# Two-layer typed graph network over destination-ordered edges with scan aggregation

A Trainium2 kernel in raw Bass, and a series of changes to it. Each change is traced through the code, then its result is given.

The kernel runs 98 chunks of 512 edge pairs through two message-passing layers over 3125 nodes, held as 25 tiles of 125 partitions. The vector engine first finds each node's last edge: it and ScalarE count `keys` into `full_rows`, the Pool queue gathers one 256-entry row of `dst` per node into `found_all`, and a second count gives `end`. TensorE projects the nodes into four rotating `bank` buffers, ScalarE copies them into `H`, and the SP queue stores two of its quarters to `d_h24`, from which `gather0` fetches source rows into the eight slots of `ring`. Later stages mask edge features, scan along edges, store to `d_run0` and `d_run1` and normalise. Explicit semaphores order the engines; `then` makes the vector engine wait for its own last instruction through `s_vec`.

## The inputs

The reference program's inputs, by name, type and shape:

~~~text
x: float32 [3125, 64]
src: int32 [100000]
dst: int32 [100000]
edge_attr_16: float32 [100000, 16]
edge_attr_32: float32 [100000, 32]
edge_type_3: int32 [100000]
node_type_2: int32 [3125]
L0_gnn_W1: float32 [2, 64, 64]
L0_gnn_b1: float32 [2, 64]
L0_gnn_W2: float32 [2, 64, 64]
L0_gnn_b2: float32 [2, 64]
L0_gnn_W3: float32 [2, 64, 64]
L0_gnn_b3: float32 [2, 64]
L0_gnn_W4: float32 [2, 64, 64]
L0_gnn_b4: float32 [2, 64]
L0_gnn_W5: float32 [3, 16, 64]
L0_gnn_b5: float32 [3, 64]
L1_gnn_We: float32 [32, 64]
L1_gnn_be: float32 [64]
L1_gnn_Wm: float32 [64, 64]
L1_gnn_bm: float32 [64]
~~~

## The kernel

This version passes the check below. Parts that the changes do not touch are left out, as marked.

~~~python
import concourse.bass as bass
from concourse import mybir
from contextlib import ExitStack
N_NODES = 3125
N_EDGES = 100000
C = 64
F0, F1 = 16, 32
T_EDGE = 3
P = 128
NP = 125
NT = N_NODES // NP
CH = 512
TILES = CH // P
CHUNKS = 2 * -(-N_EDGES // (4 * CH))
HALF = CHUNKS * CH
EP = 2 * HALF
ROW = 256
ROWS = EP // ROW
PER_P = EP // P
CUT_ROW = 2 * (HALF - 1)
DUMP = EP
EPS = 1e-7
LN_EPS = 1e-5
GROUPS = 5
BOUNDS = (0, 6, 12, 18, 23, 25)
BATCH = 4
NT_DVE = 8
RING = 8
AHEAD = 6
ZEROS = 28
ZEROS_EARLY = 7
ZEROS_NEXT = 11
FIRST = 6 * NP
WHOLE = NP // 16 * 16
BIG = 1e30
EACH = CHUNKS // 2
PAIRS = EACH
SPLIT = 2
KT = (NT + SPLIT - 1) // SPLIT
KHALF = (KT + 1) // 2
PE_J = TILES - 1
PE_EDGES = 2 * P
PAIR_EDGES = 2 * PE_EDGES
RING1 = 4
SLOTS = 4
FEATS1 = 4
ROUND = float(2 ** 23)
MIDDLE = N_NODES // 2
PICK_LEAD = 3
PICK_RING = 6
PICKED = sorted([*range(0, CHUNKS, 2), 13, 25, 37, 49, 61, 73, 85])
PICKS = len(PICKED)
UNITS = -(-PICKS // 2)
PIECES = [(u * NT + a, u * NT + b) for u in range(PICK_LEAD) for a, b in ((0, KT), (KT, NT))]
AHEAD_PIECES = len(PIECES)
while PIECES[-1][1] < UNITS * NT:
    PIECES.append((PIECES[-1][1], min(UNITS * NT, PICK_LEAD * NT + round(6.9 * (len(PIECES) - AHEAD_PIECES + 1)))))
def gnn_program(nc, t, out):
    f32, bf16, f16, i32 = mybir.dt.float32, mybir.dt.bfloat16, mybir.dt.float16, mybir.dt.int32
    ALU, ACT, AX = mybir.AluOpType, mybir.ActivationFunctionType, mybir.AxisListType
    ctx = ExitStack()
    with ctx:
        def sb(name, shape, dt=f32):
            return ctx.enter_context(nc.sbuf_tensor(name, shape, dt))
        def pb(name, cols):
            return ctx.enter_context(nc.psum_tensor(name, [P, cols], f32))
        def sem(name):
            return ctx.enter_context(nc.semaphore(name))
        def sems(name):
            return [sem(f"{name}_{s}") for s in range(2)]
        def scratch(name, shape, dt=f32):
            return nc.dram_tensor(name, shape, dt).ap()
        d_keep = scratch("d_keep", [1, EP], bf16)
        d_pen = scratch("d_pen", [1, EP], bf16)
        d_type = scratch("d_type", [1, EP], bf16)
        d_slot = scratch("d_slot", [CHUNKS, PE_EDGES], f16)
        d_part = scratch("d_part", [CHUNKS, PE_EDGES], f16)
        d_pick = scratch("d_pick", [CHUNKS, PE_EDGES], f16)
        d_h24 = scratch("d_h24", [N_NODES, 2 * C])
        d_inj = scratch("d_inj", [EP + P * NT, C])
        d_run0 = scratch("d_run0", [EP + 1, C])
# ... lines 82 to 108 left out
        H = H_all[0:NP, :, :]
        node_i = sb("node_i", [P, NT], i32)
        node = sb("node", [NP, NT])
        keys = sb("keys", [NP, ROWS], i32)
        full_rows = sb("full_rows", [NP, NT])
        row_i = sb("row_i", [P, NT], i32)
        block1 = sb("block1", [P, NT * ROW])
        found_all = block1[:, :].bitcast(i32).rearrange("p (i k) -> p i k", i=NT)
# ... lines 117 to 176 left out
        def carve(cols):
            taken[0] += cols
            return block1[:, taken[0] - cols:taken[0]]
# ... lines 180 to 202 left out
        def by_table(ap):
            return ap.rearrange("p i (w c) -> p i w c", w=2)
# ... lines 205 to 235 left out
        s_half, s_signs = sem("s_half"), sem("s_signs")
        s_typed, s_proj, s_sel = sem("s_typed"), sem("s_proj"), sem("s_sel")
        s_h24, s_h3, s_rowlists, s_lists = sem("s_h24"), sem("s_h3"), sem("s_rowlists"), sem("s_lists")
        s_row_i, s_end, s_shift = sem("s_row_i"), sem("s_end"), sem("s_shift")
        s_first_i, s_last_i, s_injzero, s_inj = sem("s_first_i"), sem("s_last_i"), sem("s_injzero"), sem("s_inj")
        s_fix, s_fixed, s_mbcol, s_mbps, s_mb_i = sem("s_fix"), sem("s_fixed"), sem("s_mbcol"), sem("s_mbps"), sem("s_mb_i")
# ... lines 242 to 270 left out
        def chunk_of(c):
            return (c % 2, c // 2, c) if 0 <= c < CHUNKS else None
        def nodes_at(g):
            return slice(BOUNDS[g], BOUNDS[g + 1])
        def size(g):
            return BOUNDS[g + 1] - BOUNDS[g]
        def group_of(i):
            return sum(i >= b for b in BOUNDS[1:])
        def batches(g):
            return [(g, n, a, min(a + BATCH, size(g))) for n, a in enumerate(range(0, size(g), BATCH))]
        batches_to = [sum(len(batches(k)) for k in range(g)) for g in range(GROUPS + 1)]
        def tiles_of(c):
            return PE_J if c in PICKED else TILES
        def rows_to(c):
            return sum(16 * 2 * tiles_of(k) for k in range(c % RING, c + 1, RING))
        def rows_of_stage0(b):
            return rows_to(max(range(b, CHUNKS, RING)))
        copies0 = [len(range(s, UNITS, 2)) for s in range(2)]
        slots0 = [16 * len(range(b, UNITS, SLOTS)) for b in range(SLOTS)]
        def columns_of(u):
            return min(2, PICKS - 2 * u) * PE_EDGES
        def rows_of_unit(u):
            first, last = PICKED[2 * u:2 * u + 2][0], PICKED[2 * u:2 * u + 2][-1]
            rows = d_pick[first:last + 1:max(last - first, 1), :].rearrange("(o a) e -> o a e", o=1)
            return rows.to_broadcast([P, columns_of(u) // PE_EDGES, PE_EDGES])
        def piece_of(tile):
            return next(p for p, (a, b) in enumerate(PIECES) if a <= tile < b)
        def first_piece(u):
            return piece_of(u * NT)
        def last_piece(u):
            return piece_of(u * NT + NT - 1)
        hot_base = [len(PIECES), 0]
        def slots_of_unit(u):
            return pick_slots[u % SLOTS][:, 0:columns_of(u)].rearrange("p (a e) -> p a e", e=PE_EDGES)
        def wait(eng, semaphore, count):
            if count > 0:
                eng.wait_ge(semaphore, count)
        @block.sync
        def _(sp):
            sp.dma_start(keys[:, :], t["keys"].to_broadcast([NP, ROWS])).then_inc(s_keys, 16)
            sp.dma_start(w_nodes[0:C, :, C:3 * C], t["W24"].rearrange("t f h -> f t h")).then_inc(s_w24, 16)
            sp.dma_start(w_nodes[C:C + 1, :, C:3 * C], t["b24"].rearrange("(a t) h -> a t h", a=1)).then_inc(s_w24, 16)
            sp.dma_start(xT[0:C], t["xT"]).then_inc(s_nodes, 16)
            sp.dma_start(ntype_i[:, :], t["node_type"].to_broadcast([C + 1, N_NODES])).then_inc(s_nodes, 16)
            for name, a, b in (("3", 3 * C, 4 * C), ("1", 0, C)):
                sp.dma_start(w_nodes[0:C, :, a:b], t["W" + name].rearrange("t f h -> f t h")).then_inc(s_w31, 16)
                sp.dma_start(w_nodes[C:C + 1, :, a:b], t["b" + name].rearrange("(a t) h -> a t h", a=1)).then_inc(s_w31, 16)
            all_idx = t["src"].rearrange("(c p) k -> p c k", p=P)
            sp.dma_start(dst_i[:, :], t["dst"].rearrange("a b -> (a b)").rearrange("(p k) -> p k", p=P)).then_inc(s_edges, 16)
            sp.dma_start(prev_i[:, :], t["dst_prev"]).then_inc(s_edges, 16)
            sp.dma_start(type_i[:, :], t["etype"]).then_inc(s_edges, 16)
            sp.dma_start(mid_i[:, :], t["mid"].to_broadcast([NP, 2])).then_inc(s_edges, 16)
            of_chunk = t["src"].rearrange("(c p) k -> c p k", p=P)
            for b in range(2):
                sp.dma_start(src_rows[b], of_chunk[:, b * C:(b + 1) * C, :]).then_inc(s_const, 16)
            sp.dma_start(ident[:, :], t["ident"]).then_inc(s_const, 16)
            sp.dma_start(half_sum[:, :], t["half_sum"]).then_inc(s_const, 16)
            sp.dma_start(type_of_row[:, :], t["type_of_row"]).then_inc(s_const, 16)
            sp.dma_start(idx[:, 0:RING, :], all_idx[:, 0:RING, :]).then_inc(s_idx[0], 16)
            flat = d_inj[0:EP, :].rearrange("(z p r) c -> z p (r c)", z=ZEROS, p=P)
            sp.wait_ge(s_zeros, 1)
            sp.wait_ge(s_nodes, 32)
            sp.wait_ge(s_w24, 32)
            for z in range(ZEROS_EARLY):
                sp.dma_start(flat[z], zeros[:, :]).then_inc(s_injzero, 16)
            sp.wait_ge(s_rowlists, 3)
            for dst, src in ((d_keep, keep_r), (d_pen, pen_r), (d_type, type_r)):
                sp.dma_start(dst.rearrange("a (p b) -> (a p) b", p=P), src[:, :]).then_inc(s_lists, 16)
            sp.wait_ge(s_slot_rows, 4)
            sp.dma_start(d_pick[0:CHUNKS, :], pick_rows).then_inc(s_slots, 16)
            for n, rows in enumerate((d_slot, d_part)):
                sp.dma_start(rows, slot_rows[:, n * PE_EDGES:(n + 1) * PE_EDGES]).then_inc(s_slots, 16)
            sp.wait_ge(s_ones, 3)
            sp.dma_start(d_run0[EP:EP + 1, :], zeros[0:1, 0:C]).then_inc(s_lists, 16)
            sp.dma_start(d_run1[EP:EP + 1, 0:C], ones[0:1, 0:C]).then_inc(s_lists, 16)
            sp.dma_start(d_run1[EP:EP + 1, C:2 * C], zeros[0:1, 0:C]).then_inc(s_lists, 16)
            of_node = d_h24.rearrange("(i p) c -> p i c", i=NT)
            sp.wait_ge(s_sel, NT)
            for a, b in ((0, WHOLE), (WHOLE, NP)):
                sp.dma_start(of_node[a:b], H[a:b, :, C:3 * C]).then_inc(s_h24, 16)
            sp.wait_ge(s_wzero, 2)
            for h in range(2):
                b = h * C
                sp.dma_start(w5[b:b + T_EDGE * F0, b:b + C], t["W5"].rearrange("t f h -> (t f) h")).then_inc(s_weights, 16)
                sp.dma_start(w5[b + T_EDGE * F0:b + T_EDGE * (F0 + 1), b:b + C], t["b5"]).then_inc(s_weights, 16)
                sp.dma_start(we[b:b + F1, b:b + C], t["We"]).then_inc(s_weights, 16)
                sp.dma_start(we[b + F1:b + F1 + 1, b:b + C], t["be"]).then_inc(s_weights, 16)
            sp.dma_start(wm[0:C, :], t["Wm"]).then_inc(s_weights, 16)
            sp.dma_start(wm[C:C + 1, :], t["bm"]).then_inc(s_weights, 16)
            for z in range(ZEROS_EARLY, ZEROS_NEXT):
                sp.dma_start(flat[z], zeros[:, :]).then_inc(s_injzero, 16)
            sp.wait_ge(s_slots, 48)
            for u in range(SLOTS):
                sp.dma_start(slots_of_unit(u), rows_of_unit(u)).then_inc(slots_in[u], 16)
            for z in range(ZEROS_NEXT, ZEROS):
                sp.dma_start(flat[z], zeros[:, :]).then_inc(s_injzero, 16)
            def load_features0(s, r, of_edge):
                wait(sp, masked[s], r)
                for h in range(2):
                    sp.dma_start(types[s][h * C:(h + 1) * C, :],
                                 d_type[:, bass.ds(of_edge[h], CH)].to_broadcast([C, CH])).then_inc(feat_in[s], 16)
                    sp.dma_start(feat[s][h * C:h * C + T_EDGE * F0, :],
                                 t["ea16x3T"][:, bass.ds(of_edge[h], CH)]).then_inc(feat_in[s], 16)
            def load_keep(s, r, of_edge):
                wait(sp, keep_copied[s], r)
                wait(sp, h3_ready[s], r)
                for h in range(2):
                    sp.dma_start(keep[s][h * C:(h + 1) * C, :],
                                 d_keep[:, bass.ds(of_edge[h], CH)].to_broadcast([C, CH])).then_inc(keep_in[s], 16)
            def load_inj(s, r, of_inj):
                wait(sp, injT[s], r)
                sp.dma_start(inj[s][:, :, :], d_inj[bass.ds(of_inj, 2 * CH), :]
                             .rearrange("(p j h) c -> p j (h c)", j=TILES, h=2)).then_inc(inj_in[s], 16)
            def halves(c):
                return [c * CH, c * CH + HALF]
            sp.wait_ge(s_lists, 96)
            for c in range(2):
                load_features0(c, 0, halves(c))
                load_keep(c, 0, halves(c))
            sp.wait_ge(s_injzero, 16 * ZEROS)
            sp.dma_start(idx[:, RING:CHUNKS, :], all_idx[:, RING:CHUNKS, :]).then_inc(s_idx[1], 16)
            def load_pick(u):
                sp.wait_ge(hot_ready[0], last_piece(u - SLOTS) + 1)
                sp.dma_start(slots_of_unit(u), rows_of_unit(u)).then_inc(slots_in[u % SLOTS], 16)
            sp.wait_ge(s_fix_row, 1)
            sp.wait_ge(s_inj, 16 * NT)
            sp.dma_start(d_inj[1:2, :], fix[0:1, :]).then_inc(s_fixed, 16)
            sp.wait_ge(s_fixed, 16)
            for c in range(2):
                load_inj(c, 0, c * (2 * CH))
            sp.dma_start(x_sb[:, :, :], t["x"].rearrange("(p i) c -> p i c", i=NT)).then_inc(s_fixed, 16)
            for c in range(2, CHUNKS):
# ... lines 403 to 409 left out
            def load_slots(u):
                if u >= SLOTS:
                    sp.wait_ge(hot_ready[u % 2], hot_base[u % 2] + 2 * ((u - SLOTS) // 2 + 1))
                sp.dma_start(slots[u % SLOTS], d_slot[2 * u:2 * u + 2, :].rearrange("(o a) e -> o (a e)", o=1)
                             .to_broadcast([P, PAIR_EDGES])).then_inc(slots_in[u % SLOTS], 16)
            def load_parts(u):
                sp.wait_ge(own_ready[u % 2], copies0[u % 2] + u // 2)
                sp.dma_start(parts[u % 2], d_part[2 * u:2 * u + 2, :].rearrange("(o a) e -> o (a e)", o=1)
                             .to_broadcast([P, PAIR_EDGES])).then_inc(parts_in[u % 2], 16)
# ... lines 419 to 424 left out
            sp.dma_start(cut0[:, :], d_run0[CUT_ROW:CUT_ROW + 1, :].to_broadcast([NP, C])).then_inc(s_cut, 16)
            def load_features1(c):
                if c >= FEATS1:
                    sp.wait_ge(z_ready[c % 2], (c - FEATS1) // 2 + 1)
                for h in range(2):
                    sp.dma_start(feat1[c % FEATS1][h * C:h * C + F1, :],
                                 t["ea32T"][:, bass.ds(halves(c)[h], CH)]).then_inc(feat1_in[c % FEATS1], 16)
            def load_pen(s, r, of_edge):
                sp.wait_ge(s_lists, 96)
                wait(sp, before_ready[s], r)
                for h in range(2):
                    sp.dma_start(keep[s][h * C:(h + 1) * C, :],
                                 d_pen[:, bass.ds(of_edge[h], CH)].to_broadcast([C, CH])).then_inc(keep_in[s], 16)
            sp.wait_ge(s_ones1, 1)
            for c in range(FEATS1):
                load_features1(c)
            for c in range(2):
                load_pen(c, 0, halves(c))
            for g in range(GROUPS):
                sp.wait_ge(s_x1, g + 1)
                for a, b in ((0, WHOLE), (WHOLE, NP)):
                    sp.dma_start(d_x1.rearrange("(p i) c -> p i c", i=NT)[a:b, nodes_at(g), :], x1[a:b, nodes_at(g), :]).then_inc(s_x1_out, 16)
            for c in range(CHUNKS):
                if c % 2 == 0 and c // 2 + SLOTS < PAIRS:
                    load_slots(c // 2 + SLOTS)
                if c % 2 == 0 and c // 2 + 2 < PAIRS:
                    load_parts(c // 2 + 2)
                if c + FEATS1 < CHUNKS:
                    load_features1(c + FEATS1)
                if c + 2 < CHUNKS:
                    load_pen(c % 2, c // 2 + 1, halves(c + 2))
            for s in range(2):
                sp.wait_ge(stored[s], 16 * 2 * EACH)
            sp.dma_start(cut1[:, :, :], d_run1[CUT_ROW:CUT_ROW + 1, :].rearrange("a (q c) -> a q c", q=2).to_broadcast([NP, 2, C])).then_inc(s_cut, 16)
            for g in range(GROUPS):
                sp.wait_ge(s_x1, GROUPS + g + 1)
                sp.dma_start(out.rearrange("(p i) c -> p i c", i=NT)[:, nodes_at(g), :], x1[:, nodes_at(g), :]).then_inc(s_x1_out, 16)
            sp.wait_ge(s_x1_out, 3 * 16 * GROUPS)
        @block.gpsimd
        def _(pool):
            pool.iota(node_i[:, :], pattern=[[1, NT]], base=0, channel_multiplier=NT).then_inc(s_iota, 1)
            pool.iota(lane_i[:, :], pattern=[[0, 1]], base=0, channel_multiplier=HALF).then_inc(s_iota, 1)
            pool.iota(slot_i[:, :], pattern=[[1, KT]], base=0, channel_multiplier=KT).then_inc(s_iota, 1)
            pool.iota(pick_i[:, :], pattern=[[NP, NT]], base=0, channel_multiplier=1).then_inc(s_iota, 1)
            pool.wait_ge(s_iota, 4)
            pool.memset(xT[C:C + 1], 1.0).then_inc(s_iota, 1)
            pool.wait_ge(s_iota, 5)
            pool.memset(w5[:, :], 0.0).then_inc(s_wzero, 1)
            pool.memset(we[:, :], 0.0).then_inc(s_wzero, 1)
            for s in range(2):
                pool.memset(feat[s][:, :], 1.0).then_inc(s_ones, 1)
            pool.memset(ones[:, :], 1.0).then_inc(s_ones, 1)
            pool.wait_ge(s_row_i, 1)
            for i in range(NT):
                pool.indirect_dma_start(out=found_all[:, i, :], out_offset=None, in_=t["dst"],
                                        in_offset=bass.IndirectOffsetOnAxis(ap=row_i[:, i:i + 1], axis=0)).then_inc(s_got[group_of(i)], 16)
            def gather0(c):
                if c in (0, RING):
                    pool.wait_ge(s_idx[c // RING], 16)
                if c == 2:
                    pool.wait_ge(s_end, 1)
                if c >= RING:
                    pool.wait_ge(q2_ready[c % 2], (c - RING) // 2 + 1)
                for h in range(2):
                    for j in range(tiles_of(c)):
                        at = h * TILES + j
                        pool.indirect_dma_start(out=ring[c % RING][:, j, h, :], out_offset=None, in_=d_h24,
                                                in_offset=bass.IndirectOffsetOnAxis(ap=idx[:, c, at:at + 1], axis=0)).then_inc(got_rows[c % RING], 16)
            def gather1(c):
                if c >= RING1:
                    pool.wait_ge(z_ready[c % 2], (c - RING1) // 2 + 1)
                for h in range(2):
                    for j in range(PE_J):
                        at = h * TILES + j
                        pool.indirect_dma_start(out=rows1[c % RING1][:, j, h, :], out_offset=None, in_=d_x1,
                                                in_offset=bass.IndirectOffsetOnAxis(ap=idx[:, c, at:at + 1], axis=0)).then_inc(got_rows[c % RING1], 16)
            pool.wait_ge(s_h24, 32)
            for c in range(AHEAD):
                gather0(c)
            pool.wait_ge(s_injzero, 16 * ZEROS)
            pool.wait_ge(s_first_i, 1)
            for i in range(NT):
                pool.indirect_dma_start(out=d_inj, out_offset=bass.IndirectOffsetOnAxis(ap=first_i[:, i:i + 1], axis=0),
                                        in_=H_all[:, i, 3 * C:4 * C], in_offset=None).then_inc(s_inj, 16)
            for c in range(AHEAD, CHUNKS):
                gather0(c)
            pool.wait_ge(s_last_i, 1)
            pool.wait_ge(s_lists, 96)
            for s in range(2):
                pool.wait_ge(stored[s], 16 * (CHUNKS // 2))
            for i in range(NT):
                pool.indirect_dma_start(out=got0_all[:, i, :], out_offset=None, in_=d_run0,
                                        in_offset=bass.IndirectOffsetOnAxis(ap=last_i[:, i:i + 1], axis=0)).then_inc(s_got[group_of(i)], 16)
            pool.wait_ge(s_x1_out, 2 * 16 * GROUPS)
            for c in range(CHUNKS):
                gather1(c)
            pool.wait_ge(s_mb_i, 1)
            for s in range(2):
                pool.wait_ge(max_out[s], 32 * (CHUNKS // 2))
            for q, of_edge in ((1, d_before), (2, d_own)):
                pool.indirect_dma_start(out=max_ab[:, q:q + 1], out_offset=None, in_=of_edge,
                                        in_offset=bass.IndirectOffsetOnAxis(ap=mb_i[:, 0:1], axis=0)).then_inc(s_mb, 16)
            for s in range(2):
                pool.wait_ge(stored[s], 16 * 2 * EACH)
            pool.indirect_dma_start(out=cross_all, out_offset=None, in_=d_run1,
                                    in_offset=bass.IndirectOffsetOnAxis(ap=cross_i[:, 0:1], axis=0)).then_inc(s_fix, 16)
            for i in range(NT):
                pool.indirect_dma_start(out=H_all[:, i, 0:2 * C], out_offset=None, in_=d_run1,
                                        in_offset=bass.IndirectOffsetOnAxis(ap=last1_i[:, i:i + 1], axis=0)).then_inc(s_got[group_of(i)], 16)
        @block.scalar
        def _(act):
            act.wait_ge(s_half, 1)
            act.wait_ge(s_keys, 16)
            for n, i in enumerate(range(NT_DVE, NT)):
                if n >= 2:
                    act.wait_ge(s_signs, n - 1)
                act.activation(sign[n % 2][:, :], keys[:, :], ACT.Sign, bias=node_half[:, i:i + 1],
                               accum_out=full_rows[:, i:i + 1]).then_inc(s_signs, 1)
            for i in range(NT):
                act.wait_ge(s_proj, i + 1)
                act.activation(H[:, i, C:3 * C], bank[i % 4][0:NP, 0:2 * C], ACT.Copy).then_inc(s_sel, 1)
            for i in range(NT):
                act.wait_ge(s_proj, NT + i + 1)
                act.activation(H[:, i, :].rearrange("p (q c) -> p q c", q=4)[:, 0::3, :],
                               bank[(NT + i) % 4][0:NP, 0:2 * C].rearrange("p (q c) -> p q c", q=2), ACT.Copy).then_inc(s_sel, 1)
            act.wait_ge(s_sel, 2 * NT)
            act.activation(by_table(table0[0]), H_by_table, ACT.Copy).then_inc(s_rounded, 1)
            act.wait_ge(s_left, 1)
            act.activation(table0[1], left0, ACT.Copy).then_inc(s_rounded, 1)
            def exponents(s, r, c):
                act.wait_ge(diff_ready[s], r + 1)
                act.activation(expo[s][:, :, :, :], diff[s][:, :, :, :], ACT.Exp).then_inc(exps_ready[s], 1)
            def widen(s, r, c):
                act.wait_ge(prob_ready[s], r + 1)
                wait(act, probT[s], r)
                act.activation(prob_wide[s][:, :, :, :], prob[s][:, :, :, :].to_broadcast([P, TILES, 2, C]),
                               ACT.Copy).then_inc(wide_ready[s], 1)
            def copy_keep(s, r, c):
                act.wait_ge(keep_in[s], 32 * (r + 1))
                wait(act, run_ready[s], r)
                act.activation(keep_late[s][:, :], keep[s][:, :], ACT.Copy).then_inc(keep_copied[s], 1)
            def copy_q2(s, r, c):
                act.wait_ge(q2_ready[s], r + 1)
                wait(act, msg_ready[s], r)
                act.activation(q2_sb[s][:, :], q_sum[s], ACT.Copy).then_inc(q2_copied[s], 1)
# ... lines 570 to 579 left out
            def store0(s, r, c):
                act.wait_ge(runT[s], r + 1)
                wait(act, stored[s], 16 * r)
                act.activation(stage0[s][:, :, :].rearrange("p j c -> p (j c)"), p_out0[:, :], ACT.Copy).then_inc(staged[s], 1)
                act.wait_ge(staged[s], r + 1)
                act.dma_start(d_run0[bass.ds(2 * CH * c, 2 * CH), :].rearrange("(p j h) c -> p j (h c)", j=TILES, h=2),
                              stage0[s][:, :, :]).then_inc(stored[s], 16)
# ... lines 587 to 617 left out
            def messages(s, r, c):
                act.wait_ge(z_ready[s], r + 1)
                if c >= 3:
                    act.wait_ge(max_out[1 - s], 32 * ((c - 3) // 2 + 1))
                act.activation(relu[c % 3][C:P, :], p_m[c % 3][C:P, :], ACT.Relu).then_inc(own_relu[s], 1)
                act.wait_ge(own_relu[s], r + 1)
                act.activation(p_m[c % 3][:, :], p_m[c % 3][:, :], ACT.Relu).then_inc(relu_ready[s], 1)
            def decays(s, r, c):
                act.wait_ge(y_ready[s], r + 1)
                act.activation(up[s], y[s][:, :], ACT.Relu).then_inc(updown_ready[s], 1)
                act.activation(down[s][:, :], y[s][:, :], ACT.Relu, scale=-1.0).then_inc(updown_ready[s], 1)
                wait(act, n_run[s], r)
                act.wait_ge(updown_ready[s], 2 * r + 2)
                act.activation(expm[s][:, :], down[s][:, :], ACT.Exp, scale=-1.0).then_inc(expm_ready[s], 1)
            def decay(s, r, c):
                if c > 0:
                    act.wait_ge(n_run[1 - s], r + s)
                act.activation(p_decay[:, :], up[s], ACT.Exp, scale=-1.0).then_inc(decay_ready[s], 1)
            def store_max(s, r, c):
                act.wait_ge(own_relu[s], r + 1)
                for of_edge, values in ((d_before, before[s][C:P, :]), (d_own, relu[c % 3][C:P, :])):
                    act.dma_start(of_edge.rearrange("(c e) a -> c (e a)", c=C)[:, bass.ds(c * CH, CH)],
                                  values).then_inc(max_out[s], 16)
# ... lines 641 to 667 left out
        def _(pe):
            pe.wait_ge(s_w24, 32)
            for i in range(NT):
                if i * NP in (0, FIRST):
                    pe.wait_ge(s_typed, 4 if i else 2)
                if i >= 4:
                    pe.wait_ge(s_sel, i - 3)
                for k in range(2):
                    ins = pe.matmul(bank[i % 4][0:NP, 0:2 * C], x_typed[k][:, i * NP:(i + 1) * NP], w_nodes[:, k, C:3 * C],
# ... lines 677 to 679 left out
            for i in range(NT):
                pe.wait_ge(s_sel, NT + i - 3)
                for k in range(2):
                    ins = pe.matmul(bank[(NT + i) % 4][0:NP, 0:2 * C], x_typed[k][:, i:N_NODES:NT],
                                    w_nodes[:, k, :].rearrange("p (q c) -> p q c", q=4)[:, 0::3, :], start=(k == 0), stop=(k == 1))
                ins.then_inc(s_proj, 1)
            pe.wait_ge(s_sel, 2 * NT)
            pe.wait_ge(s_const, 16 * 5)
            pe.wait_ge(s_end, 1)
# ... lines 689 to 729 left out
            def turn_inj(s, r, c):
                pe.wait_ge(inj_in[s], 16 * (r + 1))
                if c > 0:
                    pe.wait_ge(h3_ready[1 - s], r + s)
                for j in range(TILES):
                    ins = pe.matmul(p_inj[:, j:CH:TILES], inj[s][:, j, :], ident[:, :], is_transpose=True,
                                    start=True, stop=True)
                ins.then_inc(injT[s], 1)
            def difference(s, r, c):
                pe.wait_ge(prod_ready[s], r + 1)
                add_rows(s, c, 0).then_inc(q2_ready[s], 1)
# ... lines 741 to 814 left out
                pick(0, half)
            for c in range(-2, CHUNKS + 1):
                u, half = (c + 4) // 2, c % 2
                if u < PAIRS:
                    pick(u, half)
                if c >= CHUNKS - 4:
                    turn1(*chunk_of(c - 1))
                if c + 2 < CHUNKS:
                    project1(*chunk_of(c + 2))
                if 1 <= c < CHUNKS - 4:
                    turn1(*chunk_of(c - 1))
            pe.wait_ge(s_maxwide, 1)
            for b in range(2):
                ins = pe.matmul(bank[2][0:NP, b * C:(b + 1) * C], max_ab_wide[:, b, :], ident[0:C, 0:C],
                                start=True, stop=True)
            ins.then_inc(s_maxps, 1)
            for g in range(GROUPS):
                pe.wait_ge(s_feats, g + 1)
                for _, n, a, b in batches(g):
                    wait(pe, s_fTsb, batches_to[g])
                    for k in range(a, b):
                        ins = pe.matmul(bank[n][0:C, (k - a) * NP:(k - a + 1) * NP], acc[:, BOUNDS[g] + k, :], ident[0:NP, 0:NP], is_transpose=True,
                                        start=True, stop=True)
                    ins.then_inc(s_fT, 1)
                if g >= 2:
                    pe.wait_ge(s_x1, GROUPS + g - 1)
                for _, n, a, b in batches(g):
                    pe.wait_ge(s_fTsb, batches_to[g] + n + 1)
                    for k in range(a, b):
                        pe.matmul(wide[g % 2][0:NP, k * C:(k + 1) * C], ident[0:NP, 0:NP], x1_centred[:, BOUNDS[g] + k, :], start=True, stop=True)
                        ins = pe.matmul(wide[g % 2][0:NP, k * C:(k + 1) * C], featsT[g % 2][n][:, (k - a) * NP:(k - a + 1) * NP], wm[:, :],
                                        start=False, stop=True, skip_group_check=True)
                ins.then_inc(s_y, 1)
        @block.vector
        def _(dve):
            linked = [0]
            def then(ins):
                linked[0] += 1
                ins.then_inc(s_vec, 1)
                dve.wait_ge(s_vec, linked[0])
            def nodes_of(ap):
                return ap.unsqueeze(2).to_broadcast([NP, ap.shape[1], C])
            def channels_of(ap, tiles=NT):
                return ap.unsqueeze(1).to_broadcast([NP, tiles, C])
            def edge_row(edge):
                then(dve.tensor_scalar(in_row[:, :], edge[:, :], float(HALF), float(1 - 2 * HALF), ALU.is_ge, ALU.mult))
                then(dve.scalar_tensor_tensor(tmp_n[:, :], edge[:, :], 2.0, in_row[:, :], ALU.mult, ALU.add))
            dve.memset(zeros[:, :], 0.0).then_inc(s_zeros, 1)
            dve.wait_ge(s_iota, 4)
            dve.tensor_copy(lane[:, :], lane_i[:, :])
            then(dve.tensor_copy(node[:, :], node_i[0:NP, :]))
            dve.tensor_scalar(node_half[:, :], node[:, :], -1.0, -0.5, ALU.mult, ALU.add).then_inc(s_half, 1)
            dve.wait_ge(s_keys, 16)
            for i in range(NT_DVE):
                ins = dve.tensor_scalar(le[i % 4][:, :], keys[:, :], node[:, i:i + 1], 0.0, ALU.is_le, ALU.add,
                                        accum_out=full_rows[:, i:i + 1])
                if i % 4 == 3:
                    then(ins)
            then(dve.memset(row_i[:, :], 0))
            then(dve.memset(H_all[96:P, :, 3 * C:4 * C], 0.0))
            dve.wait_ge(s_nodes, 32)
            dve.wait_ge(s_iota, 5)
            dve.wait_ge(s_w24, 32)
            w24 = w_nodes[:, :, C:3 * C].rearrange("p t (c n) -> p t c n", n=2)
            then(dve.tensor_tensor(w24[:, :, :, 0], w24[:, :, :, 0], w24[:, :, :, 1], ALU.subtract))
            def typed_features(a, b):
                for k in range(2):
                    dve.scalar_tensor_tensor(x_typed[k][:, a:b], ntype_i[:, a:b], float(k), xT[:, a:b], ALU.is_equal, ALU.mult).then_inc(s_typed, 1)
            typed_features(0, FIRST)
            then(dve.memset(mb_col[:, :], 0.0))
            dve.wait_ge(s_signs, NT - NT_DVE)
            then(dve.tensor_scalar(full_rows[:, NT_DVE:NT], full_rows[:, NT_DVE:NT], -0.5, ROWS / 2, ALU.mult, ALU.add))
            dve.tensor_copy(row_i[0:NP, :], full_rows[:, :]).then_inc(s_row_i, 1)
            typed_features(FIRST, N_NODES)
            then(dve.memset(start[:, :], 0.0))
            then(dve.memset(last_i[:, :], 0))
            then(dve.memset(last1_i[:, :], 0))
            then(dve.tensor_scalar(first_i[:, :], node_i[:, :], float(DUMP), None, ALU.add))
            dve.wait_ge(s_edges, 64)
            dve.tensor_tensor(keep_r[:, :], dst_i[:, :], prev_i[:, :], ALU.is_equal).then_inc(s_rowlists, 1)
            then(dve.tensor_tensor(dst_step[:, :], prev_i[:, :], dst_i[:, :], ALU.subtract))
            dve.tensor_scalar(pen_r[:, :], dst_step[:, :], BIG, None, ALU.mult).then_inc(s_rowlists, 1)
            dve.tensor_copy(type_r[:, :], type_i[:, :]).then_inc(s_rowlists, 1)
            then(dve.tensor_copy(mid[:, :], mid_i[:, :]))
            then(dve.tensor_tensor(mid_same[:, :], mid[:, 0:1], mid[:, 1:2], ALU.is_equal))
            then(dve.tensor_scalar(mid_mask[:, :], node[:, :], mid[:, 1:2], None, ALU.is_equal))
            then(dve.tensor_scalar(cross[:, :], node[:, :], mid[:, 1:2], mid_same[:, :], ALU.is_equal, ALU.mult))
            then(dve.tensor_scalar(not_cross[:, :], cross[:, :], -1.0, 1.0, ALU.mult, ALU.add))
            def rounded(ap):
                then(dve.tensor_scalar(ap, ap, ROUND, None, ALU.add))
                then(dve.tensor_scalar(ap, ap, -ROUND, None, ALU.add))
            dve.wait_ge(s_const, 16 * 5)
            edge = [b[:, :, PE_J:2 * TILES:TILES].rearrange("c p h -> c h p") for b in src_rows]
            def part(ap, b):
                return ap.rearrange("c (h p) -> c h p", h=2)[:, :, b * C:(b + 1) * C]
            for b in range(2):
                dve.tensor_scalar(part(pick_rows, b), edge[b], float(-MIDDLE), None, ALU.add).then_inc(s_slot_rows, 1)
                then(dve.tensor_scalar(part(whole, b), edge[b], 1.0 / NT, -0.5 + 0.5 / NT, ALU.mult, ALU.add))
            rounded(whole)
            for b in range(2):
                then(dve.scalar_tensor_tensor(part(rest, b), part(whole, b), float(-NT), edge[b], ALU.mult, ALU.add))
            then(dve.tensor_scalar(pair_of, rest, 0.5, -0.25, ALU.mult, ALU.add))
            rounded(pair_of)
            dve.scalar_tensor_tensor(slot_rows[:, 0:PE_EDGES], whole, float(KT), pair_of, ALU.mult, ALU.add).then_inc(s_slot_rows, 1)
            dve.scalar_tensor_tensor(slot_rows[:, PE_EDGES:2 * PE_EDGES], pair_of, -2.0, rest, ALU.mult, ALU.add).then_inc(s_slot_rows, 1)
            then(dve.tensor_scalar(pick_of[:, :], pick_i[0:NP, :], float(-MIDDLE), None, ALU.add))
            then(dve.memset(prod[1][:, 0:P], 0.0))
            then(dve.tensor_copy(shift[:, 1:NP], ident[0:NP, 0:NP - 1]))
            then(dve.tensor_copy(slot_of[:, :], slot_i[:, :]))
            for i in range(NT):
                dve.wait_ge(s_got[group_of(i)], 16 * size(group_of(i)))
                ins = dve.tensor_scalar(le[i % 4][:, 0:ROW], found[:, i, :], node[:, i:i + 1], 0.0, ALU.is_le, ALU.add,
                                        accum_out=in_row[:, i:i + 1])
                if i % 4 == 3 or i == NT - 1:
                    then(ins)
            dve.scalar_tensor_tensor(end[:, :], full_rows[:, :], float(ROW), in_row[:, :], ALU.mult, ALU.add).then_inc(s_end, 1)
            dve.wait_ge(s_end, 1)
            then(dve.tensor_copy(start[:, 1:NT], end[:, 0:NT - 1]))
            then(dve.tensor_scalar(last[:, :], end[:, :], -1.0, 0.0, ALU.add, ALU.max))
            edge_row(last)
            then(dve.tensor_scalar(last_row[:, :], tmp_n[:, :], float(-EP), None, ALU.add))
            then(dve.scalar_tensor_tensor(tmp_n[:, :], last[:, :], float(-HALF), cross[:, :], ALU.add, ALU.mult))
            dve.tensor_reduce(mb_col[:, :], tmp_n[:, :], AX.X, ALU.add).then_inc(s_mbcol, 1)
            dve.wait_ge(s_mbcol, 1)
            dve.wait_ge(s_shift, 1)
# ... lines 940 to 987 left out
            def mask(s, r, c):
                dve.wait_ge(feat_in[s], 16 * 4 * (r + 1))
                wait(dve, q4_ready[s], r)
                dve.scalar_tensor_tensor(featm[s][:, :], types[s][:, :], type_of_row[:, :], feat[s][:, :],
                                         ALU.is_equal, ALU.mult).then_inc(masked[s], 1)
            def expand(s, r, c):
                dve.wait_ge(keep_in[s], 32 * (r + 1))
                dve.wait_ge(injT[s], r + 1)
                if c > 0:
                    dve.wait_ge(h3_ready[1 - s], r + s)
                dve.tensor_tensor_scan(h3d[s][:, :], keep[s][:, :], p_inj[:, :], h3d[1 - s][:, CH - 1:CH],
                                       ALU.mult, ALU.add).then_inc(h3_ready[s], 1)
            def products(s, r, c):
                dve.wait_ge(h3_ready[s], r + 1)
                dve.wait_ge(q4_ready[s], r + 1)
                wait(dve, num_ready[s], r)
                dve.scalar_tensor_tensor(prod[s][:, :], h3d[s][:, :], 0.25, q_sum[s], ALU.mult, ALU.mult).then_inc(prod_ready[s], 1)
# ... lines 1005 to 1043 left out
            def layer_norm(src, g):
                at = nodes_at(g)
                then(dve.tensor_reduce(mean[:, at], src, AX.X, ALU.add))
                then(dve.tensor_scalar(mean[:, at], mean[:, at], 1.0 / C, None, ALU.mult))
                dve.tensor_tensor(centred[:, at, :], src, nodes_of(mean[:, at]), ALU.subtract).then_inc(s_square, 1)
                return normalise(centred[:, at, :], g, 0)
# ... lines 1050 to 1063 left out
            def of_part(u):
                s = u % 2
                dve.wait_ge(parts_in[s], 16 * (u // 2 + 1))
                dve.wait_ge(picked[s], UNITS + u // 2 + 1)
                wait(dve, z_ready[1], u - 1)
                dve.scalar_tensor_tensor(own[s], parts[s], half_sum[:, 1:2], p_hot[s], ALU.is_equal, ALU.mult).then_inc(own_ready[s], 1)
            for q in range(3):
                then(dve.memset(table[q][:, NT:, :], 0.0))
            for u in range(2):
                for half in range(2):
                    one_hot(u, half)
            dve.wait_ge(s_sel, 2 * NT)
            dve.wait_ge(s_fixed, 32)
            then(dve.tensor_tensor(acc[:, :, :], x_sb[:, :, :], H[:, :, 0:C], ALU.add))
# ... lines 1078 to 1107 left out
            def summands(s, r, c):
                dve.wait_ge(expm_ready[s], r + 1)
                dve.wait_ge(before_ready[s], r + 1)
                dve.scalar_tensor_tensor(mexp[s][:, :], p_m[c % 3][:, :], EPS, expm[s][:, :],
                                         ALU.add, ALU.mult).then_inc(mexp_ready[s], 1)
# ... lines 1113 to 1164 left out
            def features_of(g):
                at = nodes_at(g)
                dve.wait_ge(s_got[g], 3 * 16 * size(g))
                then(dve.reciprocal(acc[:, at, :], got1[:, at, 0, :]))
                then(dve.tensor_tensor(acc[:, at, :], got1[:, at, 1, :], acc[:, at, :], ALU.mult))
                dve.tensor_tensor(acc[:, at, :], base[:, at, :], acc[:, at, :], ALU.add).then_inc(s_feats, 1)
            def normalised(g):
                dve.wait_ge(s_y, g + 1)
                normalise(wide[g % 2][0:NP, 0:size(g) * C].rearrange("p (i c) -> p i c", c=C), g, GROUPS).then_inc(s_x1, 1)
# ... lines 1174 to 1178 left out
def kernel(x, src, dst, edge_attr_16, edge_attr_32, edge_type_3, node_type_2,
# ... lines 1180 to 1184 left out
    def padded(a, value):
        return np.concatenate([np.asarray(a), np.full(EP - N_EDGES, value, np.int32)])
    def features(a):
        a = np.asarray(a).T
        return np.concatenate([a, np.zeros((a.shape[0], EP - N_EDGES), a.dtype)], axis=1)
# ... lines 1190 to 1215 left out
    for name, a in arrays.items():
        a = np.ascontiguousarray(a)
        feed[f"in_{name}"] = a
        aps[name] = nc.dram_tensor(f"in_{name}", a.shape, mybir.dt.from_np(a.dtype), kind="ExternalInput").ap()
    out = nc.dram_tensor("out", (N_NODES, C), mybir.dt.float32, kind="ExternalOutput").ap()
# ... lines 1221 to 1223 left out
~~~

## The check

Each version is built for the chip and then run in the instruction-level simulator with its race detector on. The run must end, and the outputs must be finite and agree with the reference within bounds. A version can fail by a data race (a PSUM bank conflict among them), a semaphore race, a deadlock, NaN or inf, wrong values, a read of memory that it has not written, or a refusal by the build. The simulator fills memory that was never written with NaN and refuses most reads of bytes that still belong to an earlier tile.

## Change 1, to the kernel above

~~~diff
--- before.py
+++ after.py
@@ -345,9 +345,10 @@
             sp.dma_start(d_run1[EP:EP + 1, 0:C], ones[0:1, 0:C]).then_inc(s_lists, 16)
             sp.dma_start(d_run1[EP:EP + 1, C:2 * C], zeros[0:1, 0:C]).then_inc(s_lists, 16)
             of_node = d_h24.rearrange("(i p) c -> p i c", i=NT)
-            sp.wait_ge(s_sel, NT)
-            for a, b in ((0, WHOLE), (WHOLE, NP)):
-                sp.dma_start(of_node[a:b], H[a:b, :, C:3 * C]).then_inc(s_h24, 16)
+            for i, k in ((0, 10), (10, 19), (19, NT)):
+                sp.wait_ge(s_sel, k)
+                for a, b in ((0, WHOLE), (WHOLE, NP)):
+                    sp.dma_start(of_node[a:b, i:k, :], H[a:b, i:k, C:3 * C]).then_inc(s_h24, 16)
             sp.wait_ge(s_wzero, 2)
             for h in range(2):
                 b = h * C
@@ -474,8 +475,9 @@
             for s in range(2):
                 pool.memset(feat[s][:, :], 1.0).then_inc(s_ones, 1)
             pool.memset(ones[:, :], 1.0).then_inc(s_ones, 1)
-            pool.wait_ge(s_row_i, 1)
             for i in range(NT):
+                if i in (0, 4, NT_DVE):
+                    pool.wait_ge(s_row_i, min(i, NT_DVE) // 4 + 1)
                 pool.indirect_dma_start(out=found_all[:, i, :], out_offset=None, in_=t["dst"],
                                         in_offset=bass.IndirectOffsetOnAxis(ap=row_i[:, i:i + 1], axis=0)).then_inc(s_got[group_of(i)], 16)
             def gather0(c):
@@ -498,7 +500,7 @@
                         at = h * TILES + j
                         pool.indirect_dma_start(out=rows1[c % RING1][:, j, h, :], out_offset=None, in_=d_x1,
                                                 in_offset=bass.IndirectOffsetOnAxis(ap=idx[:, c, at:at + 1], axis=0)).then_inc(got_rows[c % RING1], 16)
-            pool.wait_ge(s_h24, 32)
+            pool.wait_ge(s_h24, 16 * 6)
             for c in range(AHEAD):
                 gather0(c)
             pool.wait_ge(s_injzero, 16 * ZEROS)
@@ -864,13 +866,14 @@
             dve.tensor_copy(lane[:, :], lane_i[:, :])
             then(dve.tensor_copy(node[:, :], node_i[0:NP, :]))
             dve.tensor_scalar(node_half[:, :], node[:, :], -1.0, -0.5, ALU.mult, ALU.add).then_inc(s_half, 1)
+            then(dve.memset(row_i[:, :], 0))
             dve.wait_ge(s_keys, 16)
             for i in range(NT_DVE):
                 ins = dve.tensor_scalar(le[i % 4][:, :], keys[:, :], node[:, i:i + 1], 0.0, ALU.is_le, ALU.add,
                                         accum_out=full_rows[:, i:i + 1])
                 if i % 4 == 3:
                     then(ins)
-            then(dve.memset(row_i[:, :], 0))
+                    dve.tensor_copy(row_i[0:NP, i - 3:i + 1], full_rows[:, i - 3:i + 1]).then_inc(s_row_i, 1)
             then(dve.memset(H_all[96:P, :, 3 * C:4 * C], 0.0))
             dve.wait_ge(s_nodes, 32)
             dve.wait_ge(s_iota, 5)
@@ -884,7 +887,7 @@
             then(dve.memset(mb_col[:, :], 0.0))
             dve.wait_ge(s_signs, NT - NT_DVE)
             then(dve.tensor_scalar(full_rows[:, NT_DVE:NT], full_rows[:, NT_DVE:NT], -0.5, ROWS / 2, ALU.mult, ALU.add))
-            dve.tensor_copy(row_i[0:NP, :], full_rows[:, :]).then_inc(s_row_i, 1)
+            dve.tensor_copy(row_i[0:NP, NT_DVE:NT], full_rows[:, NT_DVE:NT]).then_inc(s_row_i, 1)
             typed_features(FIRST, N_NODES)
             then(dve.memset(start[:, :], 0.0))
             then(dve.memset(last_i[:, :], 0))
~~~

The change stores `d_h24` in three row ranges as `s_sel` advances, and converts `row_i` in three pieces so that the gathers into `found_all` can start sooner. Two things are to be checked: whether each `s_row_i` count awaited covers the `row_i` columns its gathers read, and whether the `s_sel` and `s_h24` counts cover every row of `d_h24` before `gather0` reads it.

`then(dve.memset(row_i[:, :], 0))` now precedes the loop over `keys` and is awaited through `s_vec`, so its zeros survive only in rows 125 to 127. At `i` of 3 and 7 the loop awaits its compare and copies columns 0:4 and 4:8, taking `s_row_i` to 1 and 2. After 17 counts of `s_signs` and the awaited rescale, columns 8:25 take it to 3. Pool's `min(i, NT_DVE) // 4 + 1` gives 1, 2 and 3 at `i` of 0, 4 and 8, so every gather reads a column already copied.

The first ScalarE loop that writes `H` adds 1 to `s_sel` per tile after writing `H[:, i, C:3 * C]`. Waits for 10, 19 and 25 therefore cover slices 0:10, 10:19 and 19:25, which meet without a gap. `WHOLE` is 112, so each slice is two DMAs, rows 0:112 and 112:125: six DMAs, 96 counts. Pool waits for `16 * 6`, the full sum, so all of `d_h24` has landed. The second ScalarE loop that writes `H` writes only its quarters 0 and 3, apart from the stored columns.

Verdict: it passes the check.

Result: the version passed the check.

## Change 2, on top of change 1

~~~diff
--- before.py
+++ after.py
@@ -26,7 +26,7 @@
 BATCH = 4
 NT_DVE = 8
 RING = 8
-AHEAD = 6
+AHEAD = 8
 ZEROS = 28
 ZEROS_EARLY = 7
 ZEROS_NEXT = 11
@@ -500,7 +500,7 @@
                         at = h * TILES + j
                         pool.indirect_dma_start(out=rows1[c % RING1][:, j, h, :], out_offset=None, in_=d_x1,
                                                 in_offset=bass.IndirectOffsetOnAxis(ap=idx[:, c, at:at + 1], axis=0)).then_inc(got_rows[c % RING1], 16)
-            pool.wait_ge(s_h24, 16 * 6)
+            pool.wait_ge(s_h24, 32)
             for c in range(AHEAD):
                 gather0(c)
             pool.wait_ge(s_injzero, 16 * ZEROS)
~~~

The change raises `AHEAD` from 6 to 8 and lowers the count of `s_h24` awaited before the first `gather0` from 96 to 32. Two things are to be checked: whether chunks 6 and 7 can be gathered before the scatter into `d_inj` without awaiting work that depends on it, and whether `s_h24` at 32 means that all of `d_h24` has landed.

`gather0` for `c` of 6 and 7 writes `ring[6]` and `ring[7]`, used by no other chunk below 8, and reads columns of `idx[:, 0:RING, :]`, awaited through `s_idx[0]` at `c` of 0. The `q2_ready` wait starts at `c >= RING`, and the `s_end` wait at `c` of 2 is met from the `found_all` gathers, issued earlier. Nothing here waits on the scatter into `d_inj`.

SP stores `d_h24` with six DMAs, two for each of the tile slices 0:10, 10:19 and 19:25, each adding 16 to `s_h24`: 96 in all. Between the pairs SP waits only for `s_sel`, so all six can be in flight together. The Trainium skill's page "DMA: Bandwidth & Descriptors" states that engines post their increments independently and that a later DMA's early completions can fill an earlier one's count. `pool.wait_ge(s_h24, 32)` can thus be met by the first pair or with counts from the last pair.

A second fault lies behind it: even the first pair alone stores only nodes 0 to 1249, while `idx` may name any of 3125. The ambiguous count comes first, at the wait, before a gather is issued.

Verdict: it fails with a semaphore race.

Result: the version failed with a semaphore race.

~~~text
SemaphoreRace: Pool (I-2263) waits for semaphore $116 s_h24 >= 32, which can be met by SP (I-94) (incremented it to 16), SP (I-95) (incremented it to 32) and also by SP (I-100) (incremented it to 80), SP (I-101) (incremented it to 96): on hardware the wait may pass after either.
~~~

## Change 3, on top of change 1

~~~diff
--- before.py
+++ after.py
@@ -26,7 +26,7 @@
 BATCH = 4
 NT_DVE = 8
 RING = 8
-AHEAD = 6
+AHEAD = 8
 ZEROS = 28
 ZEROS_EARLY = 7
 ZEROS_NEXT = 11
~~~

The change raises `AHEAD` from 6 to 8, so two more chunks are gathered before the scatter into `d_inj`. Two things are to be checked: whether `gather0` for chunks 6 and 7 has its own slots of `ring` and loaded columns of `idx`, and whether no wait within the first `AHEAD` gathers depends on `s_inj`, which rises only after them.

`RING` is 8 and `gather0` writes `ring[c % RING]`, so chunks 6 and 7 fill slots 6 and 7, which chunks 0 to 5 do not touch. Their indices are columns 6 and 7 of `idx[:, 0:RING, :]`, loaded by one DMA that SP issues before its first wait; Pool awaits its 16 counts on `s_idx[0]` at `c` of 0. Slots and indices are both in place, and the `s_end` wait at `c` of 2, which follows the printed reads of `found`, precedes both chunks.

Below `c` of 8, `gather0` waits on `s_idx[0]` and, at `c` of 2, on `s_end`; the `q2_ready` wait begins at `c >= RING`. Up to `s_end` the vector engine waits on `s_iota`, `s_keys`, `s_nodes`, `s_w24`, `s_signs`, `s_edges`, `s_const`, `s_got` and its own `s_vec`. The `s_got` counts come from `found_all` gathers that Pool issues before `gather0(0)`, so `s_inj` is not in that chain.

The next loop starts at `gather0(8)`, after the scatter. It waits for `s_idx[1]`, whose load SP issues ahead of its own `s_inj` wait, and for `q2_ready[0]` at 1. By then all 25 scatters are issued, so the work that needs `s_inj` can proceed.

Verdict: it passes the check.

Result: the version passed the check.
